# A change to a kernel

A Trainium2 kernel in Tile. Each change is traced through the code before it is run; then its result is given, and at the end why.

## The inputs

From the reference program:

~~~python
kernel_name = 'mk_gnn_preln_d2_gnn_r8_118a41'
~~~

The reference program's inputs, by name, type and shape:

~~~text
x: float32 [12500, 128]
src: int32 [200000]
dst: int32 [200000]
edge_attr_50: float32 [200000, 50]
L0_gnn_W_rel: float32 [128, 128]
L0_gnn_W_root: float32 [128, 128]
L0_gnn_b_rel: float32 [128]
L1_gnn_We1: float32 [50, 128]
L1_gnn_be1: float32 [128]
L1_gnn_We2: float32 [128, 128]
L1_gnn_be2: float32 [128]
L1_gnn_Wn1: float32 [128, 128]
L1_gnn_bn1: float32 [128]
L1_gnn_Wn2: float32 [128, 128]
L1_gnn_bn2: float32 [128]
~~~

## The kernel

This version passes the check below.

~~~python
import math
from contextlib import ExitStack
import concourse.bass as bass
import concourse.tile as tile
from concourse import mybir
from concourse.bass import ds
from concourse.masks import make_identity
from concourse._compat import with_exitstack
F32 = mybir.dt.float32
I32 = mybir.dt.int32
U8 = mybir.dt.uint8
AF = mybir.ActivationFunctionType
ALU = mybir.AluOpType
AX = mybir.AxisListType
PSUM = bass.MemoryType.PSUM
DRAM = bass.MemoryType.DRAM
P = 128
D = 128
GT = 8
GE = GT * P
W = 80
WG = 512
GL = 4
NB = 4
HB = 6
LB = 3
OB = 3
EG = 2
XB = 4
FB = 4
EP = 51
HELP = ((3, 4), (3, 5))
HC = (60, 56)
HW = 4
TABLE = 16512
HL = 16
EPS = 1e-5
def batches_of(n_nodes):
    batches = []
    n0 = 0
    while n0 < n_nodes:
        nt = min(NB, (n_nodes - n0) // P)
        rows = P if nt else n_nodes - n0
        nt = max(nt, 1)
        batches.append((n0, rows, nt))
        n0 += rows * nt
    return batches
def last_groups(n_nodes, n_edges):
    ng = -(-n_edges // GE)
    groups = []
    for end in range(NB * P, n_nodes + NB * P, NB * P):
        share = min(end / n_nodes, 1.0)
        edges = share * n_edges + 5 * math.sqrt(n_edges * share * (1 - share)) + 16
        groups.append(min(ng - 1, -(-math.ceil(edges) // GE) - 1))
    return groups
def helped(n_nodes, n_edges):
    ng = n_edges // GE
    nbt = len(last_groups(n_nodes, n_edges))
    layers = []
    for begin, (tiles, groups) in ((min(ng, -(-nbt // 2) + FB) + 1, HELP[0]), (1, HELP[1])):
        ends = [begin - 1 - -(i + 1) * groups // tiles for i in range(ng * tiles // groups)]
        slots = [ends[:i].count(e) for i, e in enumerate(ends)]
        layers.append((begin, [(e + HW, s, e) for s, e in zip(slots, ends) if e + HW < ng - 1]))
    return layers
def help_places(n_nodes, n_edges):
    places, begins, begin = [], [], 0
    for _, groups in helped(n_nodes, n_edges):
        begins.append(begin)
        places += [(j % P, begin + j // P) for j in range(len(groups))]
        begin += -(-max(len(groups), 1) // P)
    return places, begins + [begin]
def starts_needed(n_nodes, n_edges):
    ng = -(-n_edges // GE)
    need = [0] * ng
    for b, e in enumerate(last_groups(n_nodes, n_edges)):
        for g in range(e + 1, ng):
            need[g] = min((b + 1) * NB * P, n_nodes)
    return need
@with_exitstack
def kernel_body(
    ctx: ExitStack,
    tc: tile.TileContext,
    n_edges: int,
    x: bass.AP,
    src_t: bass.AP,
    dst_t: bass.AP,
    ef_t: bass.AP,
    need: bass.AP,
    help_t: bass.AP,
    w_rel_t: bass.AP,
    w_root_t: bass.AP,
    b_rel: bass.AP,
    we1: bass.AP,
    be1: bass.AP,
    we2: bass.AP,
    be2: bass.AP,
    wn1: bass.AP,
    bn1: bass.AP,
    wn2: bass.AP,
    bn2: bass.AP,
    out: bass.AP,
):
    nc = tc.nc
    N = x.shape[0]
    EF = we1.shape[0]
    assert EF <= EP == ef_t.shape[0]
    NT = src_t.shape[1]
    NG = NT // GT
    NW = -(-N // WG)
    assert NG <= 512 and N + W <= NW * WG
    ready = last_groups(N, n_edges)
    NBT = len(ready)
    batches = [(b * NB * P, min(NB, -(-(N - b * NB * P) // P))) for b in range(NBT)]
    FG = min(NG, -(-NBT // 2) + FB)
    places, blocks = help_places(N, n_edges)
    helps = [
        (layer, h, slot, e, begin, j)
        for layer, (begin, groups) in enumerate(helped(N, n_edges))
        for j, (h, slot, e) in enumerate(groups)
    ]
    helped_groups = [(layer, h) for layer, h, *_ in helps]
    def rows_of(ap, n0, rows, nt):
        return ap[n0 : n0 + rows * nt, :].rearrange("(t p) d -> p t d", p=rows)
    def all_rows(t, rows, nt):
        return t.unsqueeze(1).to_broadcast([P, NB, D])[:rows, :nt, :]
    const = ctx.enter_context(tc.tile_pool(name="const", bufs=1))
    dram = ctx.enter_context(tc.tile_pool(name="dram", bufs=1, space=DRAM))
    def single(shape, name, dtype=F32):
        return const.tile(shape, dtype, name=name)
    h0_d = dram.tile([N, D], F32, name="h0_d")
    h1_d = dram.tile([N, D], F32, name="h1_d")
    keep_d = dram.tile([N, D], F32, name="keep_d")
    both = single([P, 2 * NW * WG], "both")
    halves = both[:, : NW * WG], both[:, NW * WG :]
    agg = halves[1]
    keep = halves[0].rearrange("p (t d) -> p t d", d=D)
    both_b = both.bitcast(U8)
    src_sb = single([P, NT], "src_sb", I32)
    rel = single([P, NG, GT], "rel")
    base_i = single([1, NG], "base_i", I32)
    bad_i = single([1, 1], "bad_i", I32)
    w_root_sb, w_rel_sb = single([D, D], "w_root_sb"), single([D, D], "w_rel_sb")
    we1_sb, we2_sb = single([EF, D], "we1_sb"), single([D, D], "we2_sb")
    wn1_sb, wn2_sb = single([D, D], "wn1_sb"), single([D, D], "wn2_sb")
    be1_sb, bn1_sb = single([D, 1], "be1_sb"), single([D, 1], "bn1_sb")
    be2_sb = single([P, D], "be2_sb")
    b_rel_r, bn2_r = single([1, NB, D], "b_rel_r"), single([1, NB, D], "bn2_r")
    ident, iota = single([P, P], "ident"), single([P, WG], "iota")
    eps, ones_c, ones_r = single([P, 1], "eps"), single([P, 1], "ones_c"), single([1, P], "ones_r")
    zero = single([P, 1], "zero")
    with (
        tc.tile_pool(name="fast", bufs=1) as fp,
        tc.tile_pool(name="fast_ps", bufs=1, space=PSUM) as pp,
    ):
        def many(n, shape, name, dtype=F32):
            return [fp.tile(shape, dtype, name=f"{name}{i}") for i in range(n)]
        base_f, need_f, count = (many(1, [1, NG], n)[0] for n in ("base_f", "need_f", "count"))
        inside_n, = many(1, [P, 1], "inside_n")
        total, = many(1, [1, 2], "total")
        hs = many(HB, [P, GT, D], "hs")
        oh = many(OB, [P, GT, W], "oh")
        ef = many(2, [P, EG * GE], "ef")
        dst_i = ef[1][:, :NT].bitcast(I32).rearrange("p (g t) -> p g t", t=GT)
        hid = many(2, [P, GT * P], "hid")
        assert blocks[-1] <= GT
        help_i = hid[1][:, : blocks[-1] * P].bitcast(I32).rearrange("p (b i) -> p b i", i=P)
        st, mv = many(2, [P, NB, 6], "st"), many(2, [P, NB, 2], "mv")
        sd, rs, nm = many(2, [P, NB], "sd"), many(2, [P, NB], "rs"), many(2, [P, NB], "nm")
        stn, mvn = many(3, [P, NB, 6], "stn"), many(3, [P, NB, 2], "mvn")
        sdn, rsn, nmn = (many(3, [P, NB], n) for n in ("sdn", "rsn", "nmn"))
        xt = many(XB, [P, NB, D], "xt")
        hc = many(3, [P, P], "hc")
        hc_b = [t.bitcast(U8) for t in hc]
        help_at, = many(1, list(help_t.shape), "help_at", I32)
        h0 = many(3, [P, NB, D], "h0")
        h1 = h0[:2]
        hid2 = many(1, [P, NB * P], "hid2")
        assert NT <= EG * GE
        io_b, ap0, ap1, b3 = (pp.tile([P, WG], F32, name=f"bank{i}") for i in range(4))
        hp_b, wp_b = (pp.tile([P, 2 * WG], F32, name=f"pair{i}") for i in range(2))
        io, ap = io_b[:, :W], [ap0[:, :W], ap1[:, :W]]
        op = b3.rearrange("p (t d) -> p t d", d=D)
        wp = wp_b.rearrange("p (t d) -> p t d", d=D)
        tp = [wp_b[:, c : c + WG].rearrange("p (t d) -> p t d", d=P) for c in (0, WG)]
        b4 = hp_b[:, :WG]
        zero_b = io.bitcast(U8)[:, :4]
        AB = len(ap)
        V, A, T, G, S = nc.vector, nc.scalar, nc.tensor, nc.gpsimd, nc.sync
        sems, counts, seen, done = {}, {}, {}, {}
        def inc(ins, sem, by=1):
            if sem not in sems:
                sems[sem], counts[sem] = tc.alloc_semaphore(f"s_{sem}"), 0
            ins.then_inc(sems[sem], by)
            counts[sem] += by
            return sem, counts[sem]
        def at(engine, *needs):
            best = {}
            for need_ in needs:
                if need_ is not None:
                    best[need_[0]] = max(best.get(need_[0], 0), need_[1])
            for sem, n in best.items():
                if n > seen.get((engine.engine, sem), 0):
                    seen[engine.engine, sem] = n
                    engine.wait_ge(sems[sem], n)
        tiles_of = [min(GT, -(-(n_edges - g * GE) // P)) for g in range(NG)]
        def fetch(layer, g):
            k = layer * NG + g
            at(G, done["src", 0 if g < 8 else 1], done.get(("ap", k - (HB if g < NG - 8 else LB))))
            if layer:
                at(G, *(done["h1 out", b] for b in range(max(0, NBT - 2), NBT)))
            elif g >= FG:
                at(G, *(done["h0 out", b] for b in range(max(0, NBT - 3), NBT)))
            for t in range(tiles_of[g] - helped_groups.count((layer, g))):
                ins = G.indirect_dma_start(
                    out=hs[k % HB][:, t, :], out_offset=None,
                    in_=h1_d if layer else x if g < FG else h0_d,
                    in_offset=bass.IndirectOffsetOnAxis(
                        ap=src_sb[:, g * GT + t : g * GT + t + 1], axis=0
                    ),
                )
                done["hs", k] = inc(ins, f"hs{k % HB}", 16)
        def compare(layer, g):
            n = tiles_of[g]
            k = layer * NG + g
            at(V, done.get(("ap", k - OB)), done["rel"])
            return V.tensor_tensor(
                oh[k % OB][:, :n, :],
                io.unsqueeze(1).to_broadcast([P, n, W]),
                rel[:, g, :n].unsqueeze(2).to_broadcast([P, n, W]),
                ALU.is_equal,
            )
        def moments(xr, n, rows, st_, mv_, free):
            at(V, *free)
            for t in range(n):
                ins = V.bn_stats(st_[:rows, t, :], xr[:rows, t, :])
            at(V, inc(ins, "dve"))
            for t in range(n):
                ins = V.bn_aggr(mv_[:rows, t, :], st_[:rows, t, :])
            return inc(ins, "dve")
        def deviations(n, rows, mv_, sd_, ready_):
            at(A, ready_)
            ins = A.activation(sd_[:rows, :n], mv_[:rows, :n, 1], AF.Sqrt, bias=eps[:rows])
            return inc(ins, "act")
        def stats(xr, n, rows, st_, mv_, sd_, free):
            return deviations(n, rows, mv_, sd_, moments(xr, n, rows, st_, mv_, free))
        def scales(n, rows, mv_, sd_, rs_, nm_, ready_):
            at(V, ready_)
            ins = V.reciprocal(rs_[:rows, :n], sd_[:rows, :n])
            at(V, inc(ins, "dve"))
            ins = V.scalar_tensor_tensor(
                nm_[:rows, :n], mv_[:rows, :n, 0], -1.0, rs_[:rows, :n], op0=ALU.mult, op1=ALU.mult
            )
            return inc(ins, "dve")
        def normalized(h, xr, n, rows, rs_, nm_):
            for t in range(n):
                ins = A.activation(
                    h[:rows, t, :], xr[:rows, t, :], AF.Relu,
                    bias=nm_[:rows, t : t + 1], scale=rs_[:rows, t : t + 1],
                )
            return inc(ins, "act")
        pending, later, clock = [], [], [0]
        def push(unit):
            clock[0] += 1
            unit[0]()
            while pending:
                pending.pop()()
            pending.append(unit[1])
            while later and later[0][0] <= clock[0]:
                later.pop(0)[1]()
        def norm(g, c):
            n = min(NB, tiles_of[g] - c * NB)
            xr = hs[g % HB][:, c * NB : (c + 1) * NB, :]
            dev = []
            def first():
                dev.append(stats(xr, n, P, st[c], mv[c], sd[c], (done["hs", g], done.get(("h", c)))))
            def second():
                at(A, scales(n, P, mv[c], sd[c], rs[c], nm[c], *dev))
                done["h", c] = done["h of", g] = normalized(xr, xr, n, P, rs[c], nm[c])
            return first, second
        def load(g):
            n = min(EG, NG - g)
            e = ef[g // EG % 2]
            at(S, done.get(("hp", g - EG - 1)), done["inside"])
            ins = S.dma_start(out=e[:EP, : n * GE], in_=ef_t[:, g * GE : (g + n) * GE])
            done["ef", g // EG] = inc(ins, f"ef{g // EG % 2}", 16)
        def hidden(g):
            n = tiles_of[g] * P
            at(T, done["ef", g // EG], done.get(("hid", g - 1)), done["const"])
            e = ef[g // EG % 2][:EF, g % EG * GE : (g % EG + 1) * GE]
            for c in range(0, n, WG):
                m = min(WG, n - c)
                ins = T.matmul(hp_b[:, c : c + m], we1_sb, e[:, c : c + m], start=True, stop=True)
            done["hp", g] = inc(ins, "pe")
            at(A, done["hp", g], done.get(("wp", g - 2)), done["help"])
            ins = A.activation(hid[g % 2][:, :n], hp_b[:, :n], AF.Silu, bias=be1_sb)
            done["hid", g] = inc(ins, "act")
        def weigh(g):
            n = tiles_of[g]
            at(T, done["hid", g], done.get(("msg", g - 1)), done["keep", NBT - 1])
            if not g:
                at(T, *(done.get(("hx", k)) for k in range(NG)))
            for t in range(n):
                ins = T.matmul(
                    wp[:, t, :], hid[g % 2][:, t * P : (t + 1) * P], we2_sb, start=True, stop=True
                )
            done["wp", g] = inc(ins, "pe")
            compare(1, g)
            hook()
            at(V, done["wp", g])
            w, h = wp[:, :n, :], hs[(NG + g) % HB][:, :n, :]
            ins = V.tensor_add(w, w, be2_sb.unsqueeze(1).to_broadcast([P, n, D]))
            added = inc(ins, "dve")
            hook()
            at(V, added, done["hs", NG + g], done.get(("hx", NG + g)))
            done["msg", g] = inc(V.tensor_mul(h, w, h), "dve")
            hook()
        def scatter(layer, g):
            k = layer * NG + g
            if layer:
                at(T, done["msg", g])
            else:
                at(T, done["h of", g] if g < FG else done["hs", k], done["oh", k], done.get(("hx", k)))
            at(T, done.get(("add", k - AB)))
            for t in range(tiles_of[g]):
                ins = T.matmul(
                    ap[k % AB], hs[k % HB][:, t, :], oh[k % OB][:, t, :],
                    start=(t == 0), stop=(t == tiles_of[g] - 1),
                )
            done["ap", k] = inc(ins, "pe")
        firsts = {}
        def add(layer, g):
            k = layer * NG + g
            if g % GL == 0:
                _, firsts[k] = nc.values_load_multi_w_load_instructions(
                    base_i[0:1, g : min(g + GL, NG)],
                    engines=[mybir.EngineType.DVE], min_val=0, max_val=N - 1,
                    skip_runtime_bounds_check_because="targets are nodes",
                )
            at(V, done["ap", k], done.get(("add", k - 1)), *done["sums", layer])
            window = halves[1 - layer][:, ds(firsts[k - g % GL][g % GL], W)]
            done["add", k] = inc(V.tensor_add(window, window, ap[k % AB]), "dve")
            return done["add", k]
        def node_dma(b, sb, dram_, sem, load, second=None):
            n0, nt = batches[b]
            whole = min(nt, (N - n0) // P)
            if whole:
                parts = [(S, sb[:, :whole, :], rows_of(dram_, n0, P, whole))]
            else:
                parts = []
            if whole < nt:
                left = N - n0 - whole * P
                parts.append((second or S, sb[:left, whole, :], dram_[n0 + whole * P : N, :]))
            for engine, chip, memory in parts:
                o, i = (chip, memory) if load else (memory, chip)
                last = inc(engine.dma_start(out=o, in_=i), sem, 16)
            return last
        def node_load(b, dram_=x):
            at(S, done.get(("xt free", b % XB)))
            done["xt", b] = node_dma(b, xt[b % XB], dram_, f"xt{b % XB}", True)
        def node_first(b):
            n0, nt = batches[b]
            xr, h, i = xt[b % XB], h0[b % 3], b % 2
            dev = []
            def first():
                dev.append(
                    stats(xr, nt, P, stn[i], mvn[i], sdn[i], (done["xt", b], done.get(("h0", b - 2))))
                )
            def second():
                at(A, scales(nt, P, mvn[i], sdn[i], rsn[i], nmn[i], *dev))
                at(A, done.get(("h0 out", b - 3)), done.get(("turned", b - 3)))
                done["h0", b] = done["xt free", b % XB] = normalized(h, xr, nt, P, rsn[i], nmn[i])
                at(S, done["h0", b])
                done["h0 out", b] = node_dma(b, h, h0_d, f"h0out{b % 3}", False)
                if b + XB < NBT:
                    node_load(b + XB)
                at(T, done["h0", b], done.get(("table", b - 2)), done["ident"])
                for t in range(nt):
                    ins = T.transpose(tp[i][:, t, :], h[:, t, :], ident)
                done["turned", b] = inc(ins, "pe")
                later.append((clock[0] + 2, lambda: node_table(b, tp[i])))
            return first, second
        def node_table(b, turned):
            n0, nt = batches[b]
            m = nt * P
            at(A, done["turned", b])
            ins = A.copy(halves[0][:, n0 : n0 + m], turned.rearrange("p t d -> p (t d)")[:, :m])
            done["table", b] = inc(ins, "act")
        means = {}
        def node_sum(b):
            n0, nt = batches[b]
            at(T, done.get(("sent", b - 1)), done["const"], done["ones"], done["table", b])
            T.matmul(op[:, :nt, :], ones_r, b_rel_r[:, :nt, :], start=True, stop=False)
            for half, w_sb in zip(halves, (w_root_sb, w_rel_sb)):
                for t in range(nt):
                    s = n0 + t * P
                    ins = T.matmul(
                        op[:, t, :], half[:, s : s + P], w_sb,
                        start=False, stop=(half is agg and t == nt - 1),
                    )
                at(T, done["add", ready[b]])
            done["op", b] = inc(ins, "pe")
        def node_moments(b):
            n0, nt = batches[b]
            at(V, done["op", b], done["xt", b])
            o = op[:, :nt, :]
            ins = V.tensor_add(o, o, xt[b % XB][:, :nt, :])
            means[b] = moments(op, nt, P, stn[2], mvn[2], (inc(ins, "dve"), done.get(("h1", b - 1))))
            if b >= cleared:
                at(V, done["op", b], *done.get("columns", ()))
                ins = V.memset(halves[0][:, n0 : n0 + WG], 0.0)
                done["sums", 1].append(inc(ins, "dve"))
        def clear(b0, b1):
            at(A, done["op", b1 - 1], *done.get("columns", ()))
            s0, s1 = b0 * WG, b1 * WG
            ins = A.copy(halves[0][:, s0:s1], zero.to_broadcast([P, s1 - s0]))
            done["sums", 1].append(inc(ins, "act"))
        def node_deviations(b):
            means[b] = deviations(batches[b][1], P, mvn[2], sdn[2], means[b])
        def node_scales(b):
            means[b] = scales(batches[b][1], P, mvn[2], sdn[2], rsn[2], nmn[2], means[b])
        def node_norm(b):
            n0, nt = batches[b]
            at(A, means[b])
            if b < 2:
                at(A, *(done["h0 out", b] for b in range(max(0, NBT - 3), NBT)))
            else:
                at(A, done["h1 out", b - 2], done["keep", b - 2], done["h1 turned", b - 2])
            done["h1", b] = normalized(h1[b % 2], op, nt, P, rsn[2], nmn[2])
        def node_keep(b):
            n0, nt = batches[b]
            at(V, done["h1", b])
            ins = V.tensor_add(xt[b % XB][:, :nt, :], op[:, :nt, :], h1[b % 2][:, :nt, :])
            done["keep", b] = done["b3"] = inc(ins, "dve")
        def node_store(b):
            at(S, done["h1", b])
            if b == NBT - 1:
                at(A, done["h1", b])
            done["h1 out", b] = node_dma(b, h1[b % 2], h1_d, f"h1out{b % 2}", False, A)
            at(S, done["keep", b])
            kept = node_dma(b, xt[b % XB], keep_d, f"kept{b % XB}", False)
            done["kept", b] = done["xt free", b % XB] = kept
            if b + XB < NBT:
                node_load(b + XB)
        def node_turn(b):
            n0, nt = batches[b]
            at(T, done["h1", b], done["keep", b])
            for t in range(nt):
                ins = T.transpose(op[:, t, :], h1[b % 2][:, t, :], ident)
            done["h1 turned", b] = inc(ins, "pe")
        def node_send(b):
            n0, nt = batches[b]
            at(A, done["h1 turned", b])
            ins = A.copy(halves[1][:, n0 : n0 + nt * P], b3[:, : nt * P])
            done["sent", b] = done["b3"] = inc(ins, "act")
        def node_hidden(b):
            n0, nt = batches[b]
            m = nt * P
            at(T, done["add", NG + ready[b]], done["b3"], done["keep", NBT - 1])
            ins = T.matmul(b3[:, :m], wn1_sb, halves[0][:, n0 : n0 + m], start=True, stop=True)
            at(A, inc(ins, "pe"), done.get(("out mm", b - 1)))
            ins = A.activation(hid2[0][:, :m], b3[:, :m], AF.Silu, bias=bn1_sb)
            done["hid2", b] = done["b3"] = inc(ins, "act")
            if b + 2 < NBT:
                node_load(b + 2, keep_d)
        def node_out(b):
            n0, nt = batches[b]
            at(T, done["hid2", b], done["b3"])
            T.matmul(op[:, :nt, :], ones_r, bn2_r[:, :nt, :], start=True, stop=False)
            for t in range(nt):
                ins = T.matmul(
                    op[:, t, :], hid2[0][:, t * P : (t + 1) * P], wn2_sb,
                    start=False, stop=(t == nt - 1),
                )
            done["out mm", b] = inc(ins, "pe")
            at(V, done["out mm", b], done["xt", b])
            o = xt[b % XB][:, :nt, :]
            ins = V.tensor_add(o, op[:, :nt, :], o)
            done["ot", b] = done["b3"] = inc(ins, "dve")
        def node_out_store(b):
            at(S, done["ot", b])
            if b == NBT - 1:
                at(A, done["ot", b])
            out_done = node_dma(b, xt[b % XB], out, f"out{b % XB}", False, A)
            done["out", b] = done["xt free", b % XB] = out_done
        shares = {}
        def chunks(layer, g, engine):
            first, last = (0, HC[layer]) if engine is V else (HC[layer], P)
            for i, begin, end in shares.get((layer, g), ()):
                lo, hi = (first + round((last - first) * share / 4) * 4 for share in (begin, end))
                for c in range(lo, hi, HL):
                    yield i, c, min(c + HL, hi)
        def take(engine, chunk):
            i, lo, hi = chunk
            at(engine, done["help"])
            kind = mybir.EngineType.DVE if engine is V else mybir.EngineType.Activation
            row, block = places[i]
            _, columns = nc.values_load_multi_w_load_instructions(
                help_at[row : row + 1, block, lo:hi], engines=[kind],
                min_val=TABLE, max_val=TABLE + 4 * (NW * WG + N - 1),
                skip_runtime_bounds_check_because="sources are nodes",
            )
            return chunk, columns
        def put(engine, taken):
            (i, lo, hi), columns = taken
            kept = "sent" if helps[i][0] else "table"
            at(engine, done.get(("tile", i - 3)), *(done[kept, b] for b in range(NBT)))
            for c, place_ in zip(range(lo, hi), columns):
                to, column = hc_b[i % 3][:, 4 * c : 4 * c + 4], both_b[:, ds(place_ - TABLE, 4)]
                if engine is V:
                    ins = V.tensor_tensor(to, column, zero_b, ALU.bitwise_or)
                else:
                    ins = A.copy(to, column)
            done["columns", i, engine is V] = inc(ins, "dve" if engine is V else "act")
            done["columns"] = [done.get(("columns", i, kind)) for kind in (True, False)]
        def spread(layer, g):
            for taken in hooked:
                put(V, taken)
            hooked.clear()
            for engine, rest in ((V, hooks), (A, list(chunks(layer, g, A)))):
                for chunk in rest:
                    put(engine, take(engine, chunk))
            hooks.clear()
        hooks, hooked = [], []
        def hook():
            if hooks:
                hooked.append(take(V, hooks.pop(0)))
        def turn(i, layer):
            bank = b3[:, :P] if layer else tp[i % 2][:, 0, :]
            at(T, *(done["columns", i, kind] for kind in (True, False)))
            at(T, done["b3"] if layer else done.get(("placed", i - 2)), done["table", NBT - 1])
            done["tile", i] = inc(T.transpose(bank, hc[i % 3], ident), "pe")
        def place(i):
            layer, h, slot, *_ = helps[i]
            bank = b3[:, :P] if layer else tp[i % 2][:, 0, :]
            k = layer * NG + h
            at(A, done["tile", i], done.get(("ap", k - HB)))
            done["hx", k] = done["placed", i] = inc(A.copy(hs[k % HB][:, GT - 1 - slot, :], bank), "act")
            if layer:
                done["b3"] = done["placed", i]
        with tc.tile_critical():
            first = min(8, NG) * GT
            done["src", 0] = inc(S.dma_start(out=src_sb[:, :first], in_=src_t[:, :first]), "src0", 16)
            ins = S.dma_start(out=dst_i, in_=dst_t.rearrange("p (g t) -> p g t", t=GT))
            done["dst"] = inc(ins, "dst", 16)
            if first < NT:
                ins = S.dma_start(out=src_sb[:, first:], in_=src_t[:, first:])
            done["src", 1] = inc(ins, "src1", 16) if first < NT else done["src", 0]
            for b in range(min(XB, NBT)):
                node_load(b)
            done["need"] = inc(S.dma_start(out=need_f, in_=need), "need", 16)
            done["help"] = inc(S.dma_start(out=help_i, in_=help_t), "help", 16)
            for t, ap_ in (
                (w_root_sb, w_root_t), (b_rel_r, b_rel.unsqueeze(1).to_broadcast([1, NB, D])),
                (w_rel_sb, w_rel_t), (we1_sb, we1), (we2_sb, we2),
                (wn1_sb, wn1), (wn2_sb, wn2), (be1_sb, be1), (bn1_sb, bn1),
                (be2_sb, be2.to_broadcast([P, D])),
                (bn2_r, bn2.unsqueeze(1).to_broadcast([1, NB, D])),
            ):
                done["const"] = inc(S.dma_start(out=t, in_=ap_), "const", 16)
            ins = G.iota(
                iota, pattern=[[1, WG]], base=0, channel_multiplier=0,
                allow_small_or_imprecise_dtypes=True,
            )
            done["iota"] = inc(ins, "pool")
            at(G, inc(G.memset(ident, 0.0), "pool"))
            ins = G.affine_select(
                out=ident, in_=ident, compare_op=ALU.not_equal, fill=1.0, base=0,
                pattern=[[-1, P]], channel_multiplier=1,
            )
            done["ident"] = inc(ins, "pool")
            at(A, inc(V.memset(zero, 0.0), "dve"))
            ins = A.copy(halves[1], zero.to_broadcast([P, NW * WG]))
            done["sums", 0], done["sums", 1] = [inc(ins, "act")], []
            V.memset(eps, EPS)
            V.memset(ones_c, 1.0)
            done["ones"] = inc(V.memset(ones_r, 1.0), "dve")
            at(A, done["ones"])
            at(V, done["iota"])
            V.tensor_copy(io, iota[:, :W])
            at(V, done["help"])
            for layer, (begin, end) in enumerate(zip(blocks, blocks[1:])):
                ins = V.tensor_scalar(
                    help_at[:, begin:end, :], help_i[:, begin:end, :], 4.0,
                    float(TABLE + 4 * layer * NW * WG), op0=ALU.mult, op1=ALU.add,
                )
            done["help"] = inc(ins, "dve")
            at(V, done["dst"])
            V.tensor_copy(base_i, dst_i[0:1, :, 0])
            ins = V.tensor_copy(base_f, dst_i[0:1, :, 0])
            at(T, inc(ins, "dve"), done["ones"])
            ins = T.matmul(b4[:, :NG], ones_r, base_f, start=True, stop=True)
            base_ps = inc(ins, "pe")
            at(V, base_ps)
            ins = V.tensor_sub(rel, dst_i, b4[:, :NG].unsqueeze(2).to_broadcast([P, NG, GT]))
            done["rel"] = inc(ins, "dve")
            def check_a():
                room = ef[0][:, :NT].rearrange("p (g t) -> p g t", t=GT)
                at(V, done["rel"], done["need"])
                ins = V.tensor_scalar(room, rel, 0.0, None, op0=ALU.is_ge)
                at(V, inc(ins, "dve"))
                ins = V.scalar_tensor_tensor(room, rel, float(W), room, op0=ALU.is_lt, op1=ALU.mult)
                at(V, inc(ins, "dve"))
                V.tensor_reduce(inside_n, room, AX.XY, ALU.add)
                ins = V.tensor_tensor(count, base_f, need_f, ALU.is_lt)
                at(V, inc(ins, "dve"))
                ins = V.tensor_reduce(total[:, 1:2], count, AX.X, ALU.add)
                at(T, inc(ins, "dve"))
                ins = T.matmul(b4[0:1, :1], ones_c, inside_n, start=True, stop=True)
                done["inside"] = inc(ins, "pe")
            def check_b():
                at(V, done["inside"])
                ins = V.tensor_scalar(total[:, 0:1], b4[0:1, :1], -1.0, float(n_edges), op0=ALU.mult, op1=ALU.add)
                at(V, inc(ins, "dve"))
                ins = V.tensor_add(total[:, 0:1], total[:, 0:1], total[:, 1:2])
                at(V, inc(ins, "dve"))
                done["checked"] = inc(V.tensor_copy(bad_i, total[:, 0:1]), "dve")
            beside = {0: {}, 1: {}}
            def plan(layer, g, what):
                beside[layer].setdefault(min(max(g, 0), NG), []).append(what)
            cleared = NBT
            for layer, parts in (
                (0, (
                    (0, node_sum), (1, node_moments), (2, node_deviations), (3, node_scales),
                    (4, node_norm), (5, node_keep), (5, node_store), (5, node_turn), (6, node_send),
                )),
                (1, ((0, node_hidden), (1, node_out), (2, node_out_store))),
            ):
                begin = 0 if layer else FG
                for b in range(NBT):
                    begin = max(begin, ready[b] + 1)
                    if not layer and begin > NG - 6:
                        cleared = min(cleared, b)
                    for i, part in parts:
                        if not layer and begin > NG - 9:
                            i //= 3
                        plan(layer, begin + i, lambda b=b, part=part: part(b))
                    begin += i
            for i in range(4):
                b0, b1 = (cleared * j // 4 for j in (i, i + 1))
                if b0 < b1:
                    plan(0, NG - 5 + i, lambda b0=b0, b1=b1: clear(b0, b1))
            for b in range(min(XB, NBT)):
                plan(0, -(-NBT // 2) + 1, lambda b=b: node_load(b))
            for b in range(min(2, NBT)):
                plan(1, ready[0] - 1, lambda b=b: node_load(b, keep_d))
            placed = {}
            for i, (layer, h, _, e, begin, j) in enumerate(helps):
                tiles, groups = HELP[layer]
                for g in range(begin, e + 1):
                    lo, hi = (min(max((g + d - begin) * tiles / groups - j, 0), 1) for d in (0, 1))
                    if lo < hi:
                        shares.setdefault((layer, g), []).append((i, lo, hi))
                plan(layer, e + 1, lambda i=i, layer=layer: turn(i, layer))
                if layer:
                    placed[e + 1] = i
                else:
                    plan(0, e + 2, lambda i=i: place(i))
            plan(0, FG, check_a)
            plan(0, FG + 1, check_b)
            for g in range(0, min(2 * EG, NG), EG):
                plan(0, max(NG - 8, FG + 2), lambda g=g: load(g))
            for g in range(min(2, NG)):
                plan(0, max(NG - 7, FG + 2), lambda g=g: hidden(g))
            nothing = (lambda: None, lambda: None)
            for layer in range(2):
                fetch(layer, 0)
                if layer:
                    weigh(0)
                else:
                    done["oh", 0] = inc(compare(0, 0), "dve")
                for g in range(NG):
                    k = layer * NG + g
                    if g + 1 < NG:
                        fetch(layer, g + 1)
                    if not layer:
                        hooks.extend(chunks(0, g, V))
                        if g + 1 < NG:
                            compared = compare(0, g + 1)
                            hook()
                            if not g:
                                done["oh", 1] = inc(compared, "dve")
                        if g < FG:
                            if 2 * g < NBT:
                                push(node_first(2 * g))
                            for c in range(-(-tiles_of[g] // NB)):
                                push(norm(g, c))
                            push(node_first(2 * g + 1) if 2 * g + 1 < NBT else nothing)
                        if g:
                            done["oh", k + 1] = add(0, g - 1)
                        scatter(0, g)
                    else:
                        if g:
                            add(1, g - 1)
                        if 2 * EG <= g + 3 < NG and (g + 3) % EG == 0:
                            load(g + 3)
                        if g + 2 < NG:
                            hidden(g + 2)
                        scatter(1, g)
                        hooks.extend(chunks(1, g, V))
                        if g + 1 < NG:
                            weigh(g + 1)
                    for what in beside[layer].get(g, ()):
                        what()
                    spread(layer, g)
                    if layer and g in placed:
                        place(placed[g])
                add(layer, NG - 1)
                for what in beside[layer].get(NG, ()):
                    what()
            G.drain()
            for b in range(max(0, NBT - XB), NBT):
                at(S, done["out", b])
    with (
        tc.tile_pool(name="slow", bufs=1) as sp,
        tc.tile_pool(name="slow_ps", bufs=1, space=PSUM) as pp,
    ):
        def norm_relu(xt, rows, nt):
            st = sp.tile([P, NB, 6], F32, name="st")
            mv = sp.tile([P, NB, 2], F32, name="mv")
            for t in range(nt):
                nc.vector.bn_stats(st[:rows, t, :], xt[:rows, t, :])
                nc.vector.bn_aggr(mv[:rows, t, :], st[:rows, t, :])
            sd = sp.tile([P, NB], F32, name="sd")
            nc.scalar.activation(sd[:rows, :nt], mv[:rows, :nt, 1], AF.Sqrt, bias=eps[:rows])
            rs = sp.tile([P, NB], F32, name="rs")
            nc.vector.reciprocal(rs[:rows, :nt], sd[:rows, :nt])
            nm = sp.tile([P, NB], F32, name="nm")
            nc.vector.scalar_tensor_tensor(
                nm[:rows, :nt], mv[:rows, :nt, 0], -1.0, rs[:rows, :nt], op0=ALU.mult, op1=ALU.mult
            )
            h = sp.tile([P, NB, D], F32, name="h")
            for t in range(nt):
                nc.scalar.activation(
                    h[:rows, t, :], xt[:rows, t, :], AF.Relu,
                    bias=nm[:rows, t : t + 1], scale=rs[:rows, t : t + 1],
                )
            return h
        def all_edges(h_d, weighted):
            nc.vector.memset(agg, 0.0)
            with tc.For_i(0, NG, 1) as g:
                idx = sp.tile([P, GT], I32, name="idx")
                nc.sync.dma_start(out=idx, in_=src_t[:, ds(g * GT, GT)])
                to_i = sp.tile([P, GT], I32, name="to_i")
                nc.sync.dma_start(out=to_i, in_=dst_t[:, ds(g * GT, GT)])
                to = sp.tile([P, GT], F32, name="to")
                nc.vector.tensor_copy(to, to_i)
                hs = sp.tile([P, GT, D], F32, name="hs")
                for t in range(GT):
                    nc.gpsimd.indirect_dma_start(
                        out=hs[:, t, :], out_offset=None, in_=h_d,
                        in_offset=bass.IndirectOffsetOnAxis(ap=idx[:, t : t + 1], axis=0),
                    )
                if weighted:
                    ef = sp.tile([EF, GE], F32, name="ef")
                    nc.sync.dma_start(out=ef, in_=ef_t[:EF, ds(g * GE, GE)])
                    for c in range(0, GT, NB):
                        hp = pp.tile([P, NB * P], F32, name="hp")
                        nc.tensor.matmul(
                            hp, we1_sb, ef[:, c * P : (c + NB) * P], start=True, stop=True
                        )
                        hid = sp.tile([P, NB * P], F32, name="hid")
                        nc.scalar.activation(hid, hp, AF.Silu, bias=be1_sb)
                        wp = pp.tile([P, NB, D], F32, name="wp")
                        for t in range(NB):
                            nc.tensor.matmul(
                                wp[:, t, :], hid[:, t * P : (t + 1) * P], we2_sb,
                                start=True, stop=True,
                            )
                        msg = sp.tile([P, NB, D], F32, name="msg")
                        nc.vector.tensor_add(msg, wp, all_rows(be2_sb, P, NB))
                        nc.vector.tensor_mul(hs[:, c : c + NB, :], msg, hs[:, c : c + NB, :])
                for w in range(NW):
                    off = sp.tile([P, GT], F32, name="off")
                    nc.vector.tensor_scalar_add(off, to, float(-w * WG))
                    oh = sp.tile([P, GT, WG], F32, name="oh")
                    nc.vector.tensor_tensor(
                        oh,
                        iota.unsqueeze(1).to_broadcast([P, GT, WG]),
                        off.unsqueeze(2).to_broadcast([P, GT, WG]),
                        ALU.is_equal,
                    )
                    ap = pp.tile([P, WG], F32, name="ap")
                    for t in range(GT):
                        nc.tensor.matmul(
                            ap, hs[:, t, :], oh[:, t, :], start=(t == 0), stop=(t == GT - 1)
                        )
                    part = agg[:, w * WG : (w + 1) * WG]
                    nc.vector.tensor_add(part, part, ap)
        bad = nc.values_load(bad_i[0:1, 0:1], min_val=0, max_val=NT * P + NG)
        with tc.If(bad > 0):
            for n0, rows, nt in batches_of(N):
                xt = sp.tile([P, NB, D], F32, name="xt")
                nc.sync.dma_start(out=xt[:rows, :nt, :], in_=rows_of(x, n0, rows, nt))
                h = norm_relu(xt, rows, nt)
                nc.sync.dma_start(out=rows_of(h0_d, n0, rows, nt), in_=h[:rows, :nt, :])
                tp = pp.tile([P, NB, P], F32, name="tp")
                for t in range(nt):
                    nc.tensor.transpose(tp[:, t, :rows], h[:rows, t, :], ident[:rows, :rows])
                hT = sp.tile([P, NB, P], F32, name="hT")
                nc.scalar.copy(hT[:, :nt, :rows], tp[:, :nt, :rows])
                rp = pp.tile([P, NB, D], F32, name="rp")
                nc.tensor.matmul(
                    rp[:rows, :nt, :], ones_r[:, :rows], b_rel_r[:, :nt, :], start=True, stop=False
                )
                for t in range(nt):
                    nc.tensor.matmul(
                        rp[:rows, t, :], hT[:, t, :rows], w_root_sb, start=False, stop=(t == nt - 1)
                    )
                nc.vector.tensor_add(
                    keep[:rows, n0 // P : n0 // P + nt, :], rp[:rows, :nt, :], xt[:rows, :nt, :]
                )
            all_edges(h0_d, False)
            for n0, rows, nt in batches_of(N):
                op = pp.tile([P, NB, D], F32, name="op")
                for t in range(nt):
                    s = n0 + t * rows
                    nc.tensor.matmul(
                        op[:rows, t, :], agg[:, s : s + rows], w_rel_sb, start=True, stop=True
                    )
                kt = keep[:rows, n0 // P : n0 // P + nt, :]
                nc.vector.tensor_add(kt, op[:rows, :nt, :], kt)
                h = norm_relu(keep[:, n0 // P : n0 // P + nt, :], rows, nt)
                nc.sync.dma_start(out=rows_of(h1_d, n0, rows, nt), in_=h[:rows, :nt, :])
                nc.vector.tensor_add(kt, kt, h[:rows, :nt, :])
            all_edges(h1_d, True)
            for n0, rows, nt in batches_of(N):
                m = rows * nt
                hp = pp.tile([P, NB * P], F32, name="hp")
                nc.tensor.matmul(hp[:, :m], wn1_sb, agg[:, n0 : n0 + m], start=True, stop=True)
                hid = sp.tile([P, NB * P], F32, name="hid")
                nc.scalar.activation(hid[:, :m], hp[:, :m], AF.Silu, bias=bn1_sb)
                op = pp.tile([P, NB, D], F32, name="op")
                nc.tensor.matmul(
                    op[:rows, :nt, :], ones_r[:, :rows], bn2_r[:, :nt, :], start=True, stop=False
                )
                for t in range(nt):
                    nc.tensor.matmul(
                        op[:rows, t, :], hid[:, t * rows : (t + 1) * rows], wn2_sb,
                        start=False, stop=(t == nt - 1),
                    )
                ot = sp.tile([P, NB, D], F32, name="ot")
                nc.vector.tensor_add(
                    ot[:rows, :nt, :], op[:rows, :nt, :], keep[:rows, n0 // P : n0 // P + nt, :]
                )
                nc.sync.dma_start(out=rows_of(out, n0, rows, nt), in_=ot[:rows, :nt, :])
def kernel(**inputs):
    import numpy as np
    import concourse.bacc as bacc
    from concourse.bass_utils import run_bass_kernel_spmd
    a = {k: np.asarray(v) for k, v in inputs.items()}
    n_edges = a["src"].shape[0]
    pad = -n_edges % GE
    def by_tile(v, fill):
        return np.pad(v, (0, pad), constant_values=fill).reshape(-1, P).T
    helps = [
        (h + 1) * GT - 1 - slot
        for _, groups in helped(a["x"].shape[0], n_edges)
        for h, slot, _ in groups
    ]
    places, blocks = help_places(a["x"].shape[0], n_edges)
    help_t = np.zeros((P, blocks[-1], P), np.int32)
    for place, t in zip(places, helps):
        help_t[place] = a["src"][t * P : (t + 1) * P]
    arrays = {
        "x": a["x"],
        "src_t": by_tile(a["src"], 0),
        "dst_t": by_tile(a["dst"], -1),
        "ef_t": np.pad(a["edge_attr_50"].T, ((0, EP - a["edge_attr_50"].shape[1]), (0, pad))),
        "need": np.array([starts_needed(a["x"].shape[0], n_edges)], np.float32),
        "help_t": help_t,
        "w_rel_t": a["L0_gnn_W_rel"].T,
        "w_root_t": a["L0_gnn_W_root"].T,
        "b_rel": a["L0_gnn_b_rel"].reshape(1, -1),
        "we1": a["L1_gnn_We1"],
        "be1": a["L1_gnn_be1"].reshape(-1, 1),
        "we2": a["L1_gnn_We2"],
        "be2": a["L1_gnn_be2"].reshape(1, -1),
        "wn1": a["L1_gnn_Wn1"],
        "bn1": a["L1_gnn_bn1"].reshape(-1, 1),
        "wn2": a["L1_gnn_Wn2"],
        "bn2": a["L1_gnn_bn2"].reshape(1, -1),
    }
    arrays = {f"in_{k}": np.ascontiguousarray(v) for k, v in arrays.items()}
    nc = bacc.Bacc("TRN2", target_bir_lowering=False, num_devices=1)
    args = [
        nc.dram_tensor(k, v.shape, mybir.dt.from_np(v.dtype), kind="ExternalInput").ap()
        for k, v in arrays.items()
    ]
    args.append(nc.dram_tensor("out_x", a["x"].shape, F32, kind="ExternalOutput").ap())
    with tile.TileContext(nc) as tc:
        kernel_body(tc, n_edges, *args)
    r = run_bass_kernel_spmd(nc, [arrays], core_ids=[0])
    return r.results[0]["out_x"]
~~~

## The check

Each version is built for the chip and then run in the instruction-level simulator with its race detector on. The run must end, and the outputs must be finite and agree with the reference within bounds. A version can fail by a data race, a semaphore race, a deadlock, NaN or inf, wrong values, a read of memory that it has not written, or a refusal by the build. The simulator fills memory that was never written with NaN and refuses most reads of bytes that still belong to an earlier tile. Tile gives a tile its slot at its first write; tiles of one tag take their slots in the order in which the code first writes them, while other ready work may be reordered; a deadlock over slots is found when the kernel is built.

## Change 1, to the kernel above

~~~diff
--- before.py
+++ after.py
@@ -29,8 +29,8 @@
 XB = 4
 FB = 4
 EP = 51
-HELP = ((3, 4), (3, 5))
-HC = (60, 56)
+HELP = ((6, 5), (19, 20))
+HC = ((56, 116), (60, 128))
 HW = 4
 TABLE = 16512
 HL = 16
@@ -286,6 +286,8 @@
         def hidden(g):
             n = tiles_of[g] * P
             at(T, done["ef", g // EG], done.get(("hid", g - 1)), done["const"])
+            if g < 2:
+                at(T, done.get(("emptied", done.get("moved"))))
             e = ef[g // EG % 2][:EF, g % EG * GE : (g % EG + 1) * GE]
             for c in range(0, n, WG):
                 m = min(WG, n - c)
@@ -484,7 +486,8 @@
             done["out", b] = done["xt free", b % XB] = out_done
         shares = {}
         def chunks(layer, g, engine):
-            first, last = (0, HC[layer]) if engine is V else (HC[layer], P)
+            bounds = (0, *HC[layer], P)
+            first, last = bounds[(V, A, T).index(engine) :][:2]
             for i, begin, end in shares.get((layer, g), ()):
                 lo, hi = (first + round((last - first) * share / 4) * 4 for share in (begin, end))
                 for c in range(lo, hi, HL):
@@ -492,7 +495,7 @@
         def take(engine, chunk):
             i, lo, hi = chunk
             at(engine, done["help"])
-            kind = mybir.EngineType.DVE if engine is V else mybir.EngineType.Activation
+            kind = engine.engine
             row, block = places[i]
             _, columns = nc.values_load_multi_w_load_instructions(
                 help_at[row : row + 1, block, lo:hi], engines=[kind],
@@ -512,6 +515,23 @@
                     ins = A.copy(to, column)
             done["columns", i, engine is V] = inc(ins, "dve" if engine is V else "act")
             done["columns"] = [done.get(("columns", i, kind)) for kind in (True, False)]
+        moved = []
+        def move(taken):
+            (i, lo, hi), columns = taken
+            n = done["moved"] = done.get("moved", 0) + 1
+            bank = hp_b[:, n % 2 * WG :][:, : hi - lo]
+            at(T, done["checked"], done.get(("emptied", n - 2)), *(done["table", b] for b in range(NBT)))
+            for c, place_ in enumerate(columns):
+                column = both_b[:, ds(place_ - TABLE, 4)].bitcast(F32)
+                ins = T.matmul(bank[:, c : c + 1], ident, column, start=True, stop=True)
+            moved.append((n, i, lo, hi, bank, inc(ins, "pe")))
+        def empty():
+            for n, i, lo, hi, bank, full in moved:
+                at(A, full, done.get(("tile", i - 3)))
+                done["emptied", n] = inc(A.copy(hc[i % 3][:, lo:hi], bank), "act")
+                done["columns", i, False] = done["emptied", n]
+                done["columns"] = [done.get(("columns", i, kind)) for kind in (True, False)]
+            moved.clear()
         def spread(layer, g):
             for taken in hooked:
                 put(V, taken)
@@ -520,6 +540,8 @@
                 for chunk in rest:
                     put(engine, take(engine, chunk))
             hooks.clear()
+            for chunk in chunks(layer, g, T):
+                move(take(T, chunk))
         hooks, hooked = [], []
         def hook():
             if hooks:
@@ -660,7 +682,7 @@
             for g in range(0, min(2 * EG, NG), EG):
                 plan(0, max(NG - 8, FG + 2), lambda g=g: load(g))
             for g in range(min(2, NG)):
-                plan(0, max(NG - 7, FG + 2), lambda g=g: hidden(g))
+                plan(0, max(NG - 4, FG + 2), lambda g=g: hidden(g))
             nothing = (lambda: None, lambda: None)
             for layer in range(2):
                 fetch(layer, 0)
@@ -699,6 +721,7 @@
                         hooks.extend(chunks(1, g, V))
                         if g + 1 < NG:
                             weigh(g + 1)
+                    empty()
                     for what in beside[layer].get(g, ()):
                         what()
                     spread(layer, g)
~~~

### Trace

1. Hunks in order.
- `HELP` becomes (6,5) and (19,20). `HC` becomes a pair of bounds per layer.
- `hidden` gains a TensorE wait for g < 2.
- `chunks` splits 128 columns over V, A and T. Layer 0 is 0/56/116/128; layer 1 is 0/60/128/128.
- `take` uses `engine.engine`.
- New `move` (T writes `hp_b`, increments `pe`) and `empty` (A copies `hp_b` to `hc`, increments `act`).
- `spread` calls `move`, and `hidden(0)`, `hidden(1)` go from NG-7 to NG-4.
- `empty()` is placed before the `beside` loop.

2. Helped tiles in layer 0. Number groups q = g - begin + 1. The ends are ceil(5(i+1)/6): i = 0..5 gives q = 1,2,3,4,5,5, then 6,7 and so on. Tiles 4 and 5 share an end, so slots 0 and 1 are used. `fetch` subtracts the count of (layer, g), here 2, and `place` writes `GT - 1 - slot`, that is 7 and 6. The host computes `(h + 1) * GT - 1 - slot`, the same tiles. Every slot of `hs` is filled once.

3. Can a `tp[i % 2]` bank be reused before it is read? `turn(i)` waits for `("placed", i - 2)`, but through `.get`, so it must already be issued. At q=6 the list order is place(3), turn(4), turn(5). turn(4) needs placed 2 (q=5), and turn(5) needs placed 3, first in the list. At q=7: place(4), place(5), turn(6), which needs placed 4. At q=8 turn(7) needs placed 5. All are present.

4. Can `hc[i % 3]` be overwritten early? Tile 7 starts at q=6, since 6*6/5 = 7.2. It needs tile 4, whose `turn` is in `beside` at q=6, and `spread` follows `beside`. Tile 3 starts at q=3 and turn(0) is at q=2. Tile 8 starts at q=7 and turn(5) is at q=6. The pattern repeats every five groups, and a middle trip (tile 13, q=11, needs turn(10) at q=11) has the same order. The hook only loads registers before `spread`; its `put` runs inside `spread`.

5. Column coverage. T has round(3*share)*4 columns. Tile 3: share 0.6 at q=3 gives 8 columns, then 4 at q=4. Tile 4: 0.8 gives 8, then 4. Tile 5 gives 12 at once. Each `hi` and the next `lo` come from the same expression. In layer 1 T has the range 128 to 128, so `move` is never reached.

6. `move` operands. `ident` (128x128 fp32) is stationary, one fp32 column is moving, and the result is a [128,1] PSUM slice: ident.T @ column reproduces the column. TensorE reads SBUF and writes PSUM, so the roles are legal; `check_a` already has an N=1 fp32 matmul. Byte offsets are TABLE + 4*node, hence aligned. Whether `.bitcast(F32)` on a slice with a register offset is accepted by the builder is not decided by the printed lines. Four bytes do form one fp32 element.

7. Does `start=True` on every column damage earlier columns? The Trainium skill's PSUM page says `first_mm` clears bits, not data, and no column accumulates, so 12 columns stay intact. The copy reads exactly `hi - lo` written columns.

8. Banks of `hp_b`. `n % 2 * WG` selects a 2 KiB half, so n=1 takes the upper bank and n=2 the lower. A group touches at most two tiles: the interval starts at fractions 0, .2, .4, .6, .8 and has length 1.2. q=1 for T: tile 0 gives 12 columns; tile 1 with share 0.2 gives round(0.6)=1, 4 columns, so n=1 and n=2. At q=2, `empty` issues emptied 1 and 2 first; then n=3 waits for emptied 1 and n=4 for emptied 2. Both exist when looked up, so ScalarE's read and TensorE's write of one bank are ordered.

9. Does `move` collide with `b4`, the lower half of `hp_b`? `check_b` is planned at FG+1, which equals `begin`, and `beside` precedes `spread`. So `done["checked"]` exists, and T waits for VectorE's read of `b4`. The registers read `help_at` after `at(engine, done["help"])`. The tables are waited for by `done["table", b]`. `ident` was waited for by T in `node_first`.

10. `hidden(0)` and `hidden(1)` write both halves. The filter gives e + 4 < ng - 1, so e <= NG-6. The last move is at e and is emptied by NG-5, before `hidden` at NG-4. The wait on the last emptied covers the previous one, since both are increments of ScalarE's in-order stream on `act`. `load` at NG-8 still precedes `hidden`, and layer 1's weigh(0) comes later.

11. `turn(i)` reads all of `hc`. Its wait uses `("columns", i, False)`. `put(A)` sets it at q, and `empty` at q+1 replaces it with a later `act` value before `turn(i)`. ScalarE's own columns are earlier on the same semaphore and queue. VectorE's part has its own value.

12. Does clearing `halves[0]` overtake T's reads? `clear` starts at NG-5 and waits for `done["columns"]`. Could `empty` set that list back to an older tile, dropping a VectorE wait? It would need the last tile to give T nothing in its last group. The last-group portions of T are 12, 8, 8, 4, 4 and 12 columns for i mod 6 = 0..5, never zero. So the last emptied belongs to the last tile, its V value is the newest, and its A value follows T's reads. `node_moments` for b >= `cleared` runs at NG-5 or later, after the same `empty`.

13. Layer 1 at 19/20: ends ceil(20(i+1)/19) are distinct, so `placed[e + 1]` loses none. `turn` sits in `beside`, and `place` follows `spread` in the same group; both pass through `done["b3"]`, as do `node_hidden` and `node_out`. `place` at h-3 waits for ap(k-6), already issued.

14. Hang? Every new wait names an increment issued earlier in program order, including T's wait on emptied n-2 and A's wait on `full`, so no cycle forms. Helper storage grows by at most a block of 512 bytes, and the assertion allows eight blocks.

15. Weighing: no ordering fault follows from the lines. The riskiest new access is TensorE's reuse of `hp_b`, closed by `done["checked"]`, `done.get(("emptied", n - 2))` and the wait in `hidden`. The residual doubt is the builder's treatment of the register-offset bitcast. A pass is expected.

Verdict before the run: it passes the check (chance of passing: 77 in 100).

### Result

The version passed the check. It also gave the right result on a Trainium2 chip.

## Why change 1 passed

A near version failed with a data race:

~~~text
PsumBankConflict: PSUM bank conflict (core 0): PE WRITE(pair0_150) and the earlier DVE READ(pair0_150) both use PSUM bank 4, partitions 0-31, and nothing orders them: the earlier instruction is DVE instruction #649 and engine PE is only synchronized with DVE instructions through #637.
Prior Instruction I-2555 : DVE TensorScalarPtr wait:S[s_pe]>=46 out=[dt.float32@total0_95_set:[[2, 1], [1, 1]]] in=[dt.float32@pair0_150_set:[[1024, 1], [1, 1]], -1, 200000] op0=AluOpType.mult reverse0=False op1=AluOpType.add reverse1=False apply_transpose=False is_tensor_scalar_addr=False is_scalar_tensor_tensor=False is_tensor_tensor_scan=False negate_second_output=False  update:S[s_dve]++1
[cut]
~~~

From that version to this one:

~~~diff
--- before.py
+++ after.py
@@ -521,5 +521,5 @@
             n = done["moved"] = done.get("moved", 0) + 1
             bank = hp_b[:, n % 2 * WG :][:, : hi - lo]
-            at(T, done.get(("emptied", n - 2)), *(done["table", b] for b in range(NBT)))
+            at(T, done["checked"], done.get(("emptied", n - 2)), *(done["table", b] for b in range(NBT)))
             for c, place_ in enumerate(columns):
                 column = both_b[:, ds(place_ - TABLE, 4)].bitcast(F32)
~~~

The tightest place is the first use of `hp_b` by `move`. Its lower half is also `b4`, where `check_a` sums `inside_n` and `check_b` reads `b4[0:1, :1]` on VectorE. At group FG+1, `check_b` runs from `beside`, then `spread` calls `move`. Tile 0 gives n=1 (upper half) and tile 1 gives n=2, which writes the lower half. `done.get(("emptied", n - 2))` finds nothing for n=2, and the table waits, on ScalarE copies issued before `check_b`, do not cover this read. `done["checked"]` alone makes TensorE wait for VectorE here, and its increment follows that read.

The near version lacks only that term. Its message names the earlier read, I-2555, the `TensorScalarPtr` on `pair0` with -1 and 200000, as `check_b` writes it. PE is synchronized with DVE only through #637, while the read is #649. The PE instruction is not named; it is likely the n=2 matmul.

The read also stands in the starting kernel. There the next TensorE write of `hp_b` was in `hidden`, groups later, behind `scatter` waits on later `s_dve` values.

The deciding rule, from the message and the Trainium skill's PSUM page, is that two engines on one bank and quadrant must be ordered. Later reuse is closed by the `emptied` waits.

The trace in hindsight. The forecast was right. Step 9 decided it: `done["checked"]` exists when `move` runs, and TensorE waits for VectorE's read of `b4`. Step 8 adds the later reuse of the two halves. Recounted, the ends 1,2,3,4,5,5, the 12 and 4 columns at q=1, and the last portions 12, 8, 8, 4, 4, 12 hold. Step 14's "at most a block of 512 bytes" was not counted there, but it holds for the printed 12500 nodes: layer 1 goes from one block to two (at 200000 edges, 117 candidates become 185). Layer 0 stays at two blocks. The result settles step 6's doubt, since the build accepted the bitcast at a register offset, and it settles that the space suffices.

To carry over. When a change makes TensorE write a PSUM bank earlier than before, list every other engine's last access to that bank, read or write, under all its aliases. Check that the first write on each half waits for that access, since a `.get` wait on the buffer's previous turn is empty on the first trips.
